# A change to a kernel

A Trainium2 kernel in Tile for eight cores. Each change is traced through the code before it is run; then its result is given, and at the end why.

## The inputs

From the reference program:

~~~python
kernel_name = 'mk_adj_preln_d4_adj_r2_058dcc'
~~~

The reference program's inputs, by name, type and shape, before any split over the cores:

~~~text
x: bfloat16 [8192, 64]
adj: bfloat16 [8192, 8192]
L0_gnn_W: bfloat16 [2, 128, 64]
L1_gnn_weight: bfloat16 [64, 64]
L1_gnn_bias: bfloat16 [64]
L2_gnn_u: bfloat16 [8192, 64]
L3_gnn_W: bfloat16 [64, 128]
~~~

## The kernel

This version passes the check below.

~~~python
import concourse.bass as bass
from concourse import mybir
from concourse.masks import make_identity
BF = mybir.dt.bfloat16
F32 = mybir.dt.float32
I32 = mybir.dt.int32
A = mybir.AluOpType
AF = mybir.ActivationFunctionType
AX = mybir.AxisListType
PE = mybir.EngineType.PE
NCH = 4
R = 8
NACC = 4
NBUF = 7
EPS = 1e-5
def input_shard_spec():
    ax = ("core_a", "core_b", "hbm")
    return {"adj": (ax, None), "x": (ax, None), "L2_gnn_u": (ax, None)}
def kernel(tc, ins, outs):
    nc = tc.nc
    adj, xin, out = ins["adj"], ins["x"], outs[0]
    w0, w1, b1, u, w3 = ins["L0_gnn_W"], ins["L1_gnn_weight"], ins["L1_gnn_bias"], ins["L2_gnn_u"], ins["L3_gnn_W"]
    adj_d = adj.rearrange("(t i b) (r q c) -> b t q i r c", t=4, b=8, r=R, q=4)
    x_v = xin.rearrange("(p c a) d -> p c a d", c=NCH, a=2)
    u_v = u.rearrange("(p c a) d -> p c a d", c=NCH, a=2)
    out_v = out.rearrange("(r m p b) d -> m p r (b d)", r=R, m=2, p=64, b=8)
    with (
        tc.sbuf_pool(name="const", bufs=1) as cp,
        tc.sbuf_pool(name="nat", bufs=NBUF) as natp,
        tc.sbuf_pool(name="work", bufs=3) as wp,
        tc.psum_pool(name="accp", bufs=1) as accp,
        tc.psum_pool(name="tp", bufs=1) as tpp,
        tc.psum_pool(name="csp", bufs=1) as csp,
        tc.psum_pool(name="smp", bufs=2) as smp,
    ):
        AT = cp.tile([128, 32, 1024, 2], BF, name="AT")
        ATw = AT[:].rearrange("k j n e -> k (j n e)").bitcast(I32).rearrange("k (j n) -> k j n", j=32)
        even = cp.tile([128, R, 8, 64], BF, name="even")
        odd = [cp.tile([128, 2, R, 2, 64], BF, name=f"odd_{k}") for k in range(2)]
        hxp = [
            [even[:, :, 2 * c:2 * c + 2, :] for c in range(NCH)],
            [odd[c // 2][:, c % 2] for c in range(NCH)],
        ]
        hx = [hxp[0], hxp[1], hxp[0], hxp[1], hxp[0]]
        last = [(0, 0, 4), (1, 0, 4), (0, 4, 4), (1, 4, 2), (1, 6, 2)]
        half = [slice(m * 64, m * 64 + 64) for m, _, _ in last]
        blks = [slice(b0, b0 + nb) for _, b0, nb in last]
        yall = {
            (m, b0): odd[b0 // 4][m * 64:m * 64 + 64].rearrange("p k r a d -> p (k r a d)").rearrange("p (r b d) -> p r b d", r=R, b=4)
            for m in range(2) for b0 in (0, 4)
        }
        yout = [yall[m, b0 // 4 * 4][:, :, b0 % 4:b0 % 4 + nb] for m, b0, nb in last]
        shared = [even[:]] + [o[:] for o in odd]
        xb = cp.tile([128, NCH, 2, 64], BF, name="xb")
        nc.sync.dma_start(out=xb[:], in_=x_v)
        neghalf = cp.tile([128, 8], F32, name="neghalf")
        nc.gpsimd.memset(neghalf[:], -0.5)
        ident = cp.tile([128, 128], BF, name="ident")
        make_identity(nc, ident[:])
        warm = cp.tile([128, 1], F32, name="warm")
        nc.scalar.activation(out=warm[:], in_=neghalf[:, 0:1], func=AF.Tanh)
        wpr = {}
        def dup(q, name, src):
            t = cp.tile([128, 64], BF, name=name)
            for k in range(2):
                q.dma_start(out=t[k * 64:(k + 1) * 64, :], in_=src)
            return t
        def sel(q, name, src):
            t = cp.tile([128, 2, 64], BF, name=name)
            nc.gpsimd.memset(t[:], 0.0)
            for k in range(2):
                q.dma_start(out=t[k * 64:(k + 1) * 64, k, :], in_=src)
            return t
        def small_loads():
            w0t = dup(nc.gpsimd, "w0t", w0[0, 0:64, :])
            w0b = sel(nc.gpsimd, "w0b", w0[0, 64:128, :])
            wpr["WT"] = [None, w0t]
            wpr["WB"] = [None, w0b]
        def late_loads():
            w1t = dup(nc.sync, "w1t", w0[1, 0:64, :])
            wpr["WB"].append(sel(nc.sync, "w1b", w0[1, 64:128, :]))
            wpr["WT"] += [w1t, dup(nc.sync, "wl1", w1[:, :])]
            bias_b = cp.tile([128, 64], BF, name="bias_b")
            nc.sync.dma_start(out=bias_b[:], in_=b1[:].partition_broadcast(128))
            w3n = cp.tile([64, 128], BF, name="w3n")
            nc.sync.dma_start(out=w3n[:], in_=w3[:, :])
            ub = cp.tile([128, NCH, 2, 64], BF, name="ub")
            nc.sync.dma_start(out=ub[:], in_=u_v)
            wpr.update(w3=w3n, b=bias_b, u=ub)
        with tc.collective(replica_groups=[list(range(8))], shared_outs=shared, sems=23) as cc, tc.manual_schedule():
            sems = list(cc.sems)
            nat, arr, dma = [], [], [10.15]
            def load(free):
                k = len(nat)
                if k < 32:
                    t = natp.tile([128, 2048], BF, name="natpiece")
                    for g in range(4):
                        nc.sync.dma_start(out=t[g * 32:(g + 1) * 32, :].rearrange("i (r c) -> i r c", r=R), in_=adj_d[k // 4, k % 4, g])
                    nat.append(t)
                    dma[0] = max(dma[0], free + 1.6) + 1.59
                    arr.append(dma[0] + 0.8)
            def layernorm(xt, nb, name, mask=None, xc=None, between=()):
                st = wp.tile([128, nb, 6], F32, name=f"st{nb}", bufs=1 if nb == 8 else 3)
                mv = wp.tile([128, nb, 2], F32, name=f"mv{nb}", bufs=1 if nb == 8 else 3)
                for k in range(nb):
                    nc.vector.bn_stats(st[:, k, :], xt[:, k, :])
                for f in between:
                    f()
                for k in range(nb):
                    nc.vector.bn_aggr(mv[:, k, :], st[:, k, :])
                ve = wp.tile([128, nb], F32, name=f"ve{nb}", bufs=1 if nb == 8 else 3)
                nc.vector.tensor_scalar(out=ve[:], in0=mv[:, :, 1], scalar1=EPS, scalar2=None, op0=A.add)
                rstd = wp.tile([128, nb], F32, name=f"rstd{nb}", bufs=1 if nb == 8 else 3)
                nc.gpsimd.tensor_tensor(out=rstd[:], in0=ve[:], in1=neghalf[:, 0:nb], op=A.pow)
                xc = xc if xc is not None else wp.tile([128, nb, 64], F32, name=f"xc{nb}", bufs=1 if nb == 8 else 3)
                h = cp.tile([128, nb, 64], BF, name="h" + name)
                return h, rstd, xc, mask, xt, mv
            def layernorm_center(ln):
                h, rstd, xc, mask, xt, mv = ln
                nc.vector.tensor_tensor(out=xc[:], in0=xt, in1=mv[:, :, 0:1].to_broadcast([128, h.shape[1], 64]), op=A.subtract)
                return ln
            def layernorm_tail(ln):
                h, rstd, xc, mask, xt, mv = ln
                nb = h.shape[1]
                rb = rstd[:].unsqueeze(2).to_broadcast([128, nb, 64])
                if mask is None:
                    nc.vector.scalar_tensor_tensor(out=h[:], in0=xc[:], scalar=0.0, in1=rb, op0=A.max, op1=A.mult)
                else:
                    xm = wp.tile([128, nb, 64], F32, name=f"xm{nb}", bufs=1 if nb == 8 else 3)
                    nc.vector.scalar_tensor_tensor(out=xm[:], in0=xc[:], scalar=0.0, in1=mask, op0=A.max, op1=A.mult)
                    nc.vector.tensor_tensor(out=h[:], in0=xm[:], in1=rb, op=A.mult)
                return h
            def share(dst, src, sem):
                n = cc.remote_dma_broadcast_einops(dst, src, remote_sem=sem, repeat="R p a f -> S p R a f")
                cc.wait_inc(sem, n, acquire=[dst])
            def transpose_pair(src, name):
                pt = tpp.tile([128, 128], BF, name="pt")
                for g in range(2):
                    nc.tensor.transpose(pt[g * 64:(g + 1) * 64, :], src[:, g, :], ident[:])
                t = cp.tile([128, 128], BF, name=name)
                nc.scalar.copy(t[:], pt[:])
                return t
            for k in range(NBUF):
                load(0.0)
                if k == 3:
                    dma[0] += 3.2
            x0 = cp.tile([128, 8, 64], F32, name="x0")
            nc.vector.tensor_copy(x0[:], xb[:].rearrange("p c a d -> p (c a) d"))
            mask = cp.tile([128, NCH, 2, 64], F32, name="mask")
            h0 = layernorm_tail(layernorm_center(layernorm(x0[:], 8, "0", xc=mask[:].rearrange("p c a d -> p (c a) d"))))
            share(even[:], h0[:], sems[22])
            hT = {}
            small_loads()
            WT, WB = wpr["WT"], wpr["WB"]
            I2 = cp.tile([128, 64], BF, name="I2")
            W3f = cp.tile([128, 2, 64], BF, name="W3f")
            nc.gpsimd.memset(W3f[:], 0.0)
            W3nT = cp.tile([128, 64], BF, name="W3nT")
            def prep():
                nc.gpsimd.tensor_tensor(out=I2[:], in0=ident[:, 0:64], in1=ident[:, 64:128], op=A.add)
                pt = tpp.tile([128, 128], BF, name="pt")
                for k in range(2):
                    for g in range(2):
                        nc.tensor.transpose(pt[g * 64:(g + 1) * 64, k * 64:(k + 1) * 64], wpr["w3"][:, k * 64:(k + 1) * 64], ident[0:64, 0:64])
                nc.scalar.copy(W3nT[:], pt[:, 64:128])
                for g in range(2):
                    nc.scalar.copy(W3f[g * 64:(g + 1) * 64, g, :], pt[g * 64:(g + 1) * 64, 0:64])
                WT.append(I2)
                WT.append(W3nT)
                WB.extend([None, None, W3f])
                nc.gpsimd.tensor_scalar(out=mask[:], in0=wpr["u"][:], scalar1=0.1, scalar2=1.0 / 0.9, op0=A.is_ge, op1=A.mult)
            def dstrip(k):
                n = {29: 2, 31: 4}.get(k, 1)
                src = nat[k][:].bitcast(I32).rearrange("i (r c b) -> i r b c", r=R, b=4)
                for m in range(n):
                    nc.vector.transpose(ATw[:, m * 32 // n:(m + 1) * 32 // n, k * 32:(k + 1) * 32], src[:, m * 8 // n:(m + 1) * 8 // n])
            ones = cp.tile([128, 32], BF, name="ones")
            nc.gpsimd.memset(ones[:], 1.0)
            unit = cp.tile([128, 2], F32, name="unit")
            nc.gpsimd.memset(unit[:, 0:1], 1.0 / 32)
            nc.gpsimd.memset(unit[:, 1:2], 1.0)
            dpart = [cp.tile([128, 128], F32, name=f"dpart{b}") for b in range(8)]
            csacc = {}
            def colsum(b, part):
                if part == 0:
                    csacc[b] = csp.tile([128, 256], F32, name="cs")[:, 0:128]
                s = csacc[b]
                for k in range(part * 4, part * 4 + 4):
                    for g in range(4):
                        nc.tensor.matmul(s[g * 32:(g + 1) * 32, :], lhsT=ones[:], rhs=AT[:, 2 * k + g // 2, b * 128:(b + 1) * 128, g % 2], start=k == 0, stop=k == 15)
                if part == 3:
                    nc.scalar.copy(dpart[b][:], s)
            def stripsum(b, k):
                lo = b * 128 + k * 16
                nc.vector.tensor_reduce(out=dpart[b][:, k * 16:(k + 1) * 16], in_=AT[:, :, lo:lo + 16, :].rearrange("p j n e -> p n j e"), axis=AX.XY, op=A.add)
            def inverse(lo, hi):
                s = smp.tile([128, 4, 64], F32, name="sm")
                for b in range(lo, hi):
                    for m in range(2):
                        nc.tensor.matmul(s[m * 64:(m + 1) * 64, 0, b:b + 1], lhsT=dpart[b][:, m * 64:(m + 1) * 64], rhs=unit[:, b // 6:b // 6 + 1], start=True, stop=True, skip_group_check=True)
                d = wp.tile([128, 8], F32, name="dsum", bufs=2)
                nc.vector.tensor_scalar(out=d[:, lo:hi], in0=s[:, 0, lo:hi], scalar1=1.0, scalar2=None, op0=A.add)
                nc.vector.reciprocal(rdeg[:, lo:hi], d[:, lo:hi])
            acc, bank = {}, {}
            first = [(0, 2), (2, 4), (4, 5), (5, 6), (6, 7), (7, 8)]
            parts = [((0, 128), (128, 256))] * 2 + [((0, 128),)] * 3 + [((0, 64), (64, 128))]
            needs = (0, 0, 1, 1, 2, 3, 4, 5)
            def main(p, i, j):
                if (p, i) not in acc:
                    a = csp.tile([128, 256], F32, name="cs") if (p, i) == (2, 3) else accp.tile([128, 256], F32, name=f"acc{bank[p, i]}")
                    acc[p, i] = (a, [0, 0])
                t, n = acc[p, i]
                part, steps, lo, row, hi = 0, 2 * NCH, 0, i * 256, 256
                if p == 1:
                    part, steps, row = j // R, R, first[i][0] * 128
                    lo, hi = parts[i][part]
                    todo = [(j % R, c, g) for c in range(NCH) for g in range(2)]
                if p == 2 and i == 3:
                    part, lo, hi, j = j // 8, j // 8 * 128, j // 8 * 128 + 128, j % 8
                if p == 1:
                    pass
                elif p == 2 and j >= 4:
                    todo = [(r, j // 2, j % 2) for r in range(R)]
                else:
                    todo = [(r, j // 2, g) for r in range((j % 2) * 4, (j % 2) * 4 + 4) for g in range(2)]
                if p == 5:
                    hi = 64 * last[i][2]
                for k, (r, c, g) in enumerate(todo):
                    o = t[(k % 2) * 64:(k % 2) * 64 + 64, lo:hi]
                    if p < 5:
                        rhs = AT[:, r * 4 + c, row + lo:row + hi, g]
                    else:
                        o = o.rearrange("p (b q) -> p b q", q=64)
                        rhs = AT[:, r * 4 + c, :, g].rearrange("k (b p) -> k b p", p=128)[:, blks[i], half[i]]
                    nc.tensor.matmul(
                        o, lhsT=hx[p - 1][c][:, r, g, :], rhs=rhs,
                        start=(n[part] == 0 and k < 2), stop=(n[part] == steps - 1 and k >= len(todo) - 2),
                        skip_group_check=p == 1 or (p, i) == (2, 3),
                    )
                n[part] += 1
            ys = {}
            def evac(p, i):
                t = acc[p, i][0]
                n = last[i][2] if p == 5 else 2 * (first[i][1] - first[i][0]) if p == 1 else 4
                if n < 4 or p < 5:
                    y = wp.tile([128, 256], BF, name="ys")
                    nc.scalar.copy(y[:, 0:n * 64], t[:, 0:n * 64])
                    ys[p, i] = [y[:, k * 64:(k + 1) * 64] for k in range(n)]
                else:
                    y = [wp.tile([128, 128], BF, name=f"y5{k}") for k in range(2)]
                    nc.scalar.copy(y[0][:], t[:, 0:128])
                    nc.vector.tensor_copy(y[1][:], t[:, 128:256])
                    ys[p, i] = [y[k // 2][:, (k % 2) * 64:(k % 2) * 64 + 64] for k in range(4)]
            def smalls(p, i):
                y = ys[p, i]
                s = smp.tile([128, 4, 64], F32, name="sm")
                two = p <= 2
                for k in range(len(y)):
                    c, blk, m = (first[i][0] // 2, k // 2 + first[i][0] % 2, k % 2) if p == 1 else (i, k // 2, k % 2)
                    o = s[half[i], k, :] if p == 5 else s[m * 64:(m + 1) * 64, blk, :]
                    if two:
                        nc.tensor.matmul(o, lhsT=hT[p, c][:, m * 64:(m + 1) * 64], rhs=WB[p][:, blk, :], start=True, stop=False, skip_group_check=True)
                    nc.tensor.matmul(o, lhsT=y[k], rhs=WT[p][:], start=not two, stop=True, skip_group_check=True)
                return s if p == 5 else s[:, 0:2, :]
            hnext, inc = {}, []
            gate = cp.tile([128, 1], BF, name="gate")
            def post(p, i, s, between=()):
                if p == 1:
                    lo, hi = first[i][0] % 2, (first[i][1] - 1) % 2 + 1
                    c = first[i][0] // 2
                    h = hnext[1, c] if lo else cp.tile([128, 2, 64], BF, name=f"x1_{c}")
                    nc.scalar.activation(out=h[:, lo:hi, :], in_=s[:, lo:hi, :], func=AF.Tanh)
                    if i == 4:
                        nc.gpsimd.tensor_copy(gate[:], nat[31][:, 0:1])
                    share(hx[1][c][:, :, lo:hi, :], h[:, lo:hi, :], sems[i if i < 4 else 16 + i])
                    hnext[1, c] = h
                    return
                elif p < 5:
                    src = s
                    if p == 2:
                        src = wp.tile([128, 2, 64], F32, name="th")[:]
                        nc.scalar.activation(out=src, in_=s, func=AF.Tanh)
                    xn = x0[:, 2 * i:2 * i + 2, :]
                    nc.vector.tensor_tensor(out=xn, in0=src, in1=xn, op=A.add)
                    return layernorm(xn, 2, f"{p}_{i}", mask=mask[:, i] if p == 3 else None, between=between)
                else:
                    y = cp.tile([128, 4, 64], BF, name=f"y{i}")
                    nb = last[i][2]
                    h = y[half[i], 0:nb]
                    if i < 4:
                        f = wp.tile([128, 4, 64], F32, name="yf")
                        nc.vector.tensor_tensor(out=f[half[i], 0:nb], in0=s[half[i], 0:nb], in1=rdeg[half[i], blks[i]].unsqueeze(2).to_broadcast([64, nb, 64]), op=A.mult)
                        nc.vector.tensor_tensor(out=h, in0=f[half[i], 0:nb], in1=x0[half[i], blks[i], :], op=A.add)
                    else:
                        for k in range(nb):
                            b = last[i][1] + k
                            nc.vector.scalar_tensor_tensor(out=y[half[i], k, :], in0=s[half[i], k, :], scalar=rdeg[half[i], b:b + 1], in1=x0[half[i], b, :], op0=A.mult, op1=A.add)
                    inc.append(cc.remote_dma_broadcast_einops(yout[i], h, remote_sem=sems[16 + min(i, 3)], repeat="R p a f -> S p R a f"))
                    if i == 4:
                        cc.wait_inc(sems[19], inc[3] + inc[4], acquire=[yout[3], yout[4]])
                    elif i < 3:
                        cc.wait_inc(sems[16 + i], inc[i], acquire=[yout[i]])
                    if i != 3:
                        b0 = last[i][1] // 4 * 4
                        nc.sync.dma_start(out=out_v[last[i][0]][:, :, b0 * 64:b0 * 64 + 256], in_=yall[last[i][0], b0].rearrange("p r b d -> p r (b d)"))
                    return
                send(p, i, h)
            def post_tail(p, i, ln):
                send(p, i, layernorm_tail(ln))
            def send(p, i, h):
                share(hx[p][i], h[:], sems[(p - 1) * NCH + i])
                hnext[p, i] = h
            def add_bias():
                for i in range(NCH):
                    xn = x0[:, 2 * i:2 * i + 2, :]
                    nc.gpsimd.tensor_tensor(out=xn, in0=xn, in1=wpr["b"][:].unsqueeze(1).to_broadcast([128, 2, 64]), op=A.add)
            def own_T(p, i):
                if p == 1:
                    hT[2, i] = transpose_pair(hnext[1, i], f"hT2_{i}")
                elif p == 4:
                    hT[5, i] = transpose_pair(hnext[4, i], f"hT5_{i}")
            def own_mm(i):
                t = hT[5, i]
                s = csp.tile([128, 256], F32, name="cs")[:, 0:128].rearrange("p (a d) -> p a d", a=2)
                for blk in range(2):
                    for m in range(2):
                        nc.tensor.matmul(s[m * 64:(m + 1) * 64, blk, :], lhsT=t[:, m * 64:(m + 1) * 64], rhs=WB[5][:, blk, :], start=True, stop=True, skip_group_check=True)
                xr = x0[:, 2 * i:2 * i + 2, :]
                nc.vector.tensor_tensor(out=xr, in0=s, in1=xr, op=A.add)
            rdeg = cp.tile([128, 8], F32, name="rdeg")
            LAT = {1: 5.5, 2: 5.0, 3: 5.0, 4: 5.0, 5: 3.0}
            t, dve = 12.0, 16.5
            nd = 0
            bready = {}
            avail = {}
            left = {(p, i): (len(parts[i]) * R if p == 1 else 4 * NCH if (p, i) == (2, 3) else 2 * NCH) for p in range(1, 6) for i in range({1: 6, 5: 5}.get(p, NCH))}
            todo = [(p, i, j) for (p, i), n in left.items() for j in range(n)]
            bfree = [0.0] * NACC
            lns = {}
            csum = [(b, k) for b in range(6) for k in range(4)]
            ssum = [(b, k) for b in (6, 7) for k in range(8)]
            csfree = 0.0
            events = [(22.0, 3, 0, 0), (71.2, 4, 0, 0)]
            while todo or events or nd < 32:
                assert t < 400.0
                while nd < 32 and t >= arr[nd]:
                    dve = max(dve, arr[nd]) + (1.17 if nd < 31 else 1.27)
                    dstrip(nd)
                    load(dve)
                    if len(nat) == 32 and len(wpr["WT"]) == 2:
                        late_loads()
                    bready[nd // 4, nd % 4] = dve + 0.1
                    nd += 1
                if nd == 32 and ssum and ((3, 3) in avail and dve <= t + 1.0 or left[2, 0] > 0 and dve <= t + 0.3) and not any(e[0] < t + 0.4 and e[1] in (0, 2, 7) for e in events):
                    stripsum(*ssum.pop(0))
                    dve = max(dve, t) + 1.1
                    if not ssum:
                        events.append((t + 6.0, 5, 6, 8))
                ev = sorted(e for e in events if e[0] <= t)
                if ev:
                    e = ev[0]
                    events.remove(e)
                    _, kind, p, i = e
                    t += 0.1
                    if kind == 0:
                        due = [e for e in events if e[1] == 7] if 1 < p < 5 else []
                        events = [e for e in events if e not in due]
                        lns[p, i] = post(p, i, smalls(p, i), [lambda w=w: post_tail(w[2], w[3], lns[w[2], w[3]]) for w in due])
                        if 1 < p < 5:
                            dve = max(dve, t + 0.4) + 1.3
                            layernorm_center(lns[p, i])
                            events.append((t + 1.2, 7, p, i))
                        avail[p + 1, i] = t + {1: (6.2, 5.5, 5.5, 5.0, 5.0, 2.0), 2: (4.8, 5.0, 5.7, 6.0)}.get(p, (4.8,) * 6)[i]
                        if p == 1 and i < 4:
                            w = 0.33 * (first[i][1] - first[i][0])
                            dma[0] += w
                            for k in range(nd, len(arr)):
                                arr[k] += w if arr[k] > t + 3.4 else 0.0
                        if p == 4 or p == 1 and i not in (2, 4):
                            events.append((t + LAT[p] - 1.5, 1, p, first[i][0] // 2 if p == 1 else i))
                    elif kind == 1:
                        own_T(p, i)
                        if p == 4:
                            events.append((t + 0.7, 2, p, i))
                    elif kind == 2:
                        own_mm(i)
                    elif kind == 3:
                        for k in range(NCH):
                            hT[1, k] = transpose_pair(h0[:, 2 * k:2 * k + 2, :], f"hT1_{k}")
                    elif kind == 4:
                        prep()
                    elif kind == 5:
                        inverse(p, i)
                        t += 0.05 * (i - p)
                    elif kind == 7:
                        post_tail(p, i, lns[p, i])
                        t -= 0.1
                        if (p, i) == (2, 3):
                            add_bias()
                        dve = max(dve, t + 0.9) + 0.3
                    continue
                def ok(w):
                    p, i, j = w
                    if p == 1:
                        b, q = first[i][0] + (j // R if i < 2 else 0), 1 if i == 5 and j < R else 3
                        if t < 22.5 or bready.get((b, q), 1e9) - (0.5 if b == 7 and j < R and j % R < 4 else 0.8 - 0.3 * (j % R // 2) if j >= R and b == 7 else 0.0) > t:
                            return False
                    elif (p, i) == (2, 3):
                        return (j < 8 or left[2, 3] <= 8) and bready.get((6 + j // 8, 3), 1e9) <= t and not csum and csfree <= t and avail.get((2, needs[j % 8]), 1e9) <= t
                    elif avail.get((p, needs[j] if p == 2 else j // 2), 1e9) > t or p == 2 and (left[1, i] > 0 or i == 2 and left[1, 3] > 0):
                        return False
                    return (p, i) in bank or min(bfree) <= t
                cand = [w for w in todo if ok(w)]
                late = csum and left[3, 3] == 0
                if cand and not (late and csfree <= t):
                    w = p, i, j = min(cand)
                    todo.remove(w)
                    if (p, i) not in bank and (p, i) != (2, 3):
                        bank[p, i] = bfree.index(min(bfree))
                        bfree[bank[p, i]] = 1e9
                    main(p, i, j)
                    t += 0.27 if (p, i) == (2, 3) else 0.525 if 1 < p < 5 or p == 5 and i < 3 else 0.27 if p == 5 else 0.27 if i < 5 else 0.17
                    left[p, i] -= 1
                    if left[p, i] == 0:
                        evac(p, i)
                        if (p, i) != (2, 3):
                            bfree[bank[p, i]] = t + 0.5
                        events.append((t + (0.5 if p <= 2 else 0.7), 0, p, i))
                elif csum and bready.get((csum[0][0], 3), 1e9) <= t and csfree <= t:
                    b, k = csum.pop(0)
                    colsum(b, k)
                    t += 0.27
                    if k == 3:
                        csfree = t + 0.6
                        if b in (2, 5):
                            events.append((t + 0.7, 5, b - 2, b + 1))
                else:
                    t += 0.05
~~~

## The check

Each version is built for the chip and then run in the instruction-level simulator with its race detector on. The run must end, and the outputs must be finite and agree with the reference within bounds. A version can fail by a data race, a semaphore race, a deadlock, NaN or inf, wrong values, a read of memory that it has not written, or a refusal by the build. The simulator fills memory that was never written with NaN and refuses most reads of bytes that still belong to an earlier tile. Tile gives a tile its slot at its first write; tiles of one tag take their slots in the order in which the code first writes them, while other ready work may be reordered; a deadlock over slots is found when the kernel is built.

## Change 1, to the kernel above

~~~diff
--- before.py
+++ after.py
@@ -351,11 +351,11 @@
                         late_loads()
                     bready[nd // 4, nd % 4] = dve + 0.1
                     nd += 1
-                if nd == 32 and ssum and ((3, 3) in avail and dve <= t + 1.0 or left[2, 0] > 0 and dve <= t + 0.3) and not any(e[0] < t + 0.4 and e[1] in (0, 2, 7) for e in events):
+                if nd == 32 and ssum and ((3, 3) in avail and dve <= t + (0.3 if left[4, 1] else 1.0) or left[2, 0] > 1 and dve <= t + 0.3) and not any(e[1] in (0, 2, 7) for e in events) and (left[2, 0] > 0 or left[4, 1] == 0 or 1 not in left.values()):
                     stripsum(*ssum.pop(0))
                     dve = max(dve, t) + 1.1
                     if not ssum:
-                        events.append((t + 6.0, 5, 6, 8))
+                        events.append((t + 2.0, 5, 6, 8))
                 ev = sorted(e for e in events if e[0] <= t)
                 if ev:
                     e = ev[0]
@@ -433,6 +433,6 @@
                     if k == 3:
                         csfree = t + 0.6
                         if b in (2, 5):
-                            events.append((t + 0.7, 5, b - 2, b + 1))
+                            events.append((t + (0.7 if b == 2 else 14.0), 5, b - 2, b + 1))
                 else:
                     t += 0.05
~~~

### Trace

1. Hunk 1 alters the emission test of `stripsum`. The DVE allowance becomes 0.3 while `left[4, 1]` is nonzero. The early window needs `left[2, 0] > 1`. Any pending event of kind 0, 2 or 7 blocks it, and a clause on `1 not in left.values()` is added. `inverse(6, 8)` moves from +6.0 to +2.0. Hunk 2 moves `inverse(3, 6)` from +0.7 to +14.0 and leaves `inverse(0, 3)`. Buffers touched: `AT` (read), `unit` (read), `dpart[3..7]`, `rdeg`, tags `sm` (2 PSUM slots) and `dsum` (2). No shape, operand or semaphore index changes.

2. Is any strip lost? The loop is `while todo or events or nd < 32`, which does not mention `ssum`. If strips remained at the end, `inverse(6, 8)` would never be emitted and `rdeg[:, 6:8]` would stay unwritten. The first reader is `post(5, 2)`, with `last[2] = (0, 4, 4)` and so `blks[2]` = 4:8. All 16 strips plus 2.0 must fit before it, so the clock is run by hand.

3. Arrivals: `arr[k]` is about 14.15 + 1.59(k+1), plus up to 1.98 from the `w` shifts, so `arr[31]` is near 67 and `dve` near 68.3. Phase 1 ends near 69. `left[2, 0]` falls to 1 near 69, when j = 6 becomes available. The early window therefore yields about one strip at t = 68. `AT` is complete by then, since `nd == 32` follows `dstrip(31)` in program order.

4. Phase 2: `avail[2, 5]` comes near 71.6, (2,0) to (2,2) end near 73, (2,3) ends near 75.7. `post(2, 3)` near 76.3 puts (3, 3) into `avail`; its tail leaves `dve` near 78.8. Phase 3 starts near 77.5 and waits on `avail[3, 3]` at about 82.4. From 78.5 to 82.4 nothing of kind 0, 2 or 7 is pending and `left` holds no 1: three or four strips, running total about 5.

5. Middle trips: each phase-3 group costs about 4.2 us, with about 2 us blocked between the kind-0 and kind-7 events. (3,2) and (3,3) give about one strip each, total 7. After the tail of (3,3) near 96.6 the wait for `avail[4, 3]` near 100.1 gives about three, total 10. Once (4,1) ends near 103 the allowance is 1.0 and the `1 not in` clause is satisfied: about two near 105 to 106.5 and two near 109.5 to 111, total 14.

6. Last trips: phase 5 begins near 112.5 and (5,0) cannot finish before `avail[5, 3]`, about 118. After the tail of (4,3) near 114.4 two strips fit before its `own_mm` pair, total 16. `inverse(6, 8)` follows near 118. (5,2) needs eight 0.525 steps after (5,1) ends near 121, so `post(5, 2)` is near 125.7. Several further strips would still fit between 117 and 123, so errors of a few trips in this estimate do not starve it.

7. Can `inverse(3, 6)` at +14 miss `post(5, 0)`, which reads `rdeg` 0:4? (2,3) requires `not csum`, so `colsum(5, 3)` is emitted before about 73; +14 is at most 87, against about 120. `dpart[3..5]` were copied by `nc.scalar.copy(dpart[b][:], s)` before that, so those bytes are written.

8. Can +2.0 make `inverse(6, 8)` read `dpart[6]` or `dpart[7]` too soon? The 2.0 only places emission. The last `stripsum` is emitted earlier, and Tile orders the matmul's read behind the DVE write. At worst the TensorE queue stalls a little.

9. Can a slot cycle form in `sm` or `dsum`? `inverse` allocates `s`, writes it and reads it into `d` in the same call. `smalls` is followed at once by `post`, which emits every reader of its `s`. Every earlier tile's accessors thus precede the next first write, for `dsum` too. For `cs`, `csum` is empty before (2,3) starts, and `own_mm` comes only after the `post` of a phase-4 group.

10. A PSUM bank conflict from the moved inverses? The Trainium skill's PSUM page states that two engines on one bank and quadrant collide. Here the TensorE writes and DVE reads fall within one `sm` tile, which Tile serializes, and live tiles have separate banks. Its `start=True` matmuls are single-step, so cleared bits lose no partial sum.

11. Do shares change? `send`, `post` and `wait_inc` keep their semaphores and counts; strips only move on the DVE queue.

12. The riskiest access is the `rdeg[:, 6:8]` read in `post(5, 2)`; the phase-5 window of step 6, which emits `inverse(6, 8)` several microseconds of model time ahead, closes it. The forecast is a pass, with the residual risk in the hand-run clock.

Verdict before the run: it passes the check (chance of passing: 89 in 100).

### Result

The version passed the check.

## Why change 1 passed

A near version read memory that it had not written, or went out of bounds:

~~~text
concourse.bass_interp.WorkerFailure: Worker process crashed during simulation: 1 (exit code 1), 2 (exit code 1), 3 (exit code 1), 4 (exit code 1), 5 (exit code 1), 6 (exit code 1), 7 (exit code 1), 8 (exit code 1)
Worker 1 raised RuntimeError: Attempt to read data for sbuf tensor rdeg_225 (id: 44) accessed memory that's partially uninitialized
(The other workers' errors are in this exception's `raised`, and on stderr.)
~~~

From that version to this one:

~~~diff
--- before.py
+++ after.py
@@ -352,9 +352,9 @@
                     bready[nd // 4, nd % 4] = dve + 0.1
                     nd += 1
-                if nd == 32 and ssum and ((3, 3) in avail and dve <= t + (0.3 if left[4, 3] else 1.0) or left[2, 0] > 1 and dve <= t + 0.3) and not any(e[1] in (0, 2, 7) for e in events) and (left[2, 0] > 0 or left[4, 3] == 0 or 1 not in left.values()):
+                if nd == 32 and ssum and ((3, 3) in avail and dve <= t + (0.3 if left[4, 1] else 1.0) or left[2, 0] > 1 and dve <= t + 0.3) and not any(e[1] in (0, 2, 7) for e in events) and (left[2, 0] > 0 or left[4, 1] == 0 or 1 not in left.values()):
                     stripsum(*ssum.pop(0))
                     dve = max(dve, t) + 1.1
                     if not ssum:
-                        events.append((t + 6.0, 5, 6, 8))
+                        events.append((t + 2.0, 5, 6, 8))
                 ev = sorted(e for e in events if e[0] <= t)
                 if ev:
~~~

The change holds because emission of `inverse(6, 8)` stays ahead of the first code that reads `rdeg` columns 6 and 7. In this kernel the Python model clock decides emission order, and Tile orders a read only behind writes already emitted. The columns are written by `nc.vector.reciprocal(rdeg[:, lo:hi], d[:, lo:hi])`, emitted only after `ssum` is empty plus a delay. The first reader is `post(5, 2)`, where `blks[2]` is 4:8.

In the near version the 0.3 allowance and the `1 not in left.values()` test last until `left[4, 3]` is 0, and the delay is 6.0. Its run stopped on `rdeg_225` "partially uninitialized": some columns were written, others not. The lines that differ move only the strips and `inverse(6, 8)`, and columns 0:6 are emitted at the same place in both versions, so the unwritten columns are 6:8. The message does not name the reader; the multiply by `rdeg[half[i], blks[i]]` in `post(5, 2)`, which reads 4:8, fits "partially".

The passing version relaxes both tests once `left[4, 1]` is 0, two phase-4 groups sooner, and emits the inverse 2.0 after the last strip. Which of the two edits alone would suffice is not run. Columns 3:6, moved by the +14.0, are emitted long before phase 5, since `(2, 3)` needs `not csum`. The rule comes from the code and the message.

On a chip. No chip run of this version is shown, and a pass in the simulator leaves that open.

The trace in hindsight. The forecast was right. Steps 2 and 6 decided it: they asked whether `rdeg[:, 6:8]` can be read before `inverse(6, 8)` is emitted and put the first reader at `post(5, 2)`, which is the kind of fault the near version showed. Step 7 closed columns 3:6 soundly. The strip counts and times in steps 3 to 6 are hand estimates ("about"), not exact; the pass confirms the order, not those numbers. Step 6's claim that later slips would not starve it stays an estimate, and the near version shows the margin is lost with a later window and delay.

To carry over. When a Python clock decides the emission order of a Tile kernel, and a gate or delay on a producer changes, check that every producer is emitted before the first emitted reader of its bytes.
